# A change to a kernel

A Trainium2 kernel in raw Bass. Each change is traced through the code before it is run; then its result is given, and at the end why.

## The inputs

From the reference program:

~~~python
kernel_name = 'mk_decoder_preln_d1_seqx_r4_866df9'
~~~

The reference program's inputs, by name, type and shape:

~~~text
x: float32 [16, 256, 256]
ctx_1024: float32 [16, 256, 256]
L0_attn_ln1_w: float32 [256]
L0_attn_Wq: float32 [256, 256]
L0_attn_Wk: float32 [256, 256]
L0_attn_Wv: float32 [256, 256]
L0_attn_rel_bias: float32 [32, 16]
L0_attn_scale: float32 [16]
L0_attn_Wo: float32 [256, 256]
L0_attn_ln2_w: float32 [256]
L0_attn_W1: float32 [256, 1024]
L0_attn_W2: float32 [1024, 256]
L0_xattn_Wq: float32 [256, 256]
L0_xattn_Wk: float32 [256, 256]
L0_xattn_Wv: float32 [256, 256]
L0_xattn_Wo: float32 [256, 256]
L0_xattn_lambda_param: float32 []
L0_xattn_ln1_g: float32 [256]
L0_xattn_ln1_b: float32 [256]
L0_xattn_ln2_g: float32 [256]
L0_xattn_ln2_b: float32 [256]
L0_xattn_ffn_w1: float32 [256, 1024]
L0_xattn_ffn_b1: float32 [1024]
L0_xattn_ffn_w2: float32 [1024, 256]
L0_xattn_ffn_b2: float32 [256]
L0_ffn_scale: float32 [256]
L0_ffn_centroids: float32 [8, 256]
L0_ffn_up_w: float32 [8, 256, 1024]
L0_ffn_down_w: float32 [8, 512, 256]
~~~

## The kernel

This version passes the check below. Parts that the changes do not touch are left out, as marked.

~~~python
from contextlib import ExitStack
import numpy as np
import concourse.bass as bass
import concourse.mybir as mybir
F32 = mybir.dt.float32
F32R = mybir.dt.float32r
F16 = mybir.dt.float16
BF16 = mybir.dt.bfloat16
I32 = mybir.dt.int32
U32 = mybir.dt.uint32
ALU = mybir.AluOpType
ACT = mybir.ActivationFunctionType
AX_X = mybir.AxisListType.X
P = 128
B, S, D = 16, 256, 256
T = S // P
C = D // P
H0, D0 = 16, 16
# ... lines 19 to 24 left out
BUCKETS = 32
NT = B * T
TILES_MAX = NT + E - 1
SHARED = 22980
QUARTERS = 4
ROUTE_IN_TILE = 25
ROUTE_EXPERTS = ROUTE_IN_TILE + QUARTERS + 3
ROUTE_ALL = ROUTE_EXPERTS + 6
# ... lines 33 to 38 stand in the diff
def b_s(*heads):
    return ("score", "B", heads)
PLAN = [a_s(0, 1), a_s(2, 3), ("lengths", "C", 0), ("out", "D", 0), ("out", "D", 1), ("rows", "C", 0)]
# ... lines 42 to 45 left out
def _banks():
    out = []
    def add(banks, jobs):
        out.extend((job, banks[n % len(banks)]) for n, job in enumerate(jobs))
# ... lines 50 to 74 left out
BANKS, BANK_OF = {}, {}
# ... lines 76 to 80 left out
class Turn:
    def __init__(self, phase, k):
        self.first, self.count, self.stages = PHASES[phase]
        self.phase, self.k = phase, k
    def batch(self, stage):
        return self.k + (self.first - "PABDC".index(stage))
    def _before(self, job, counted):
        bank = [j for j in BANKS[BANK_OF[job]] if counted(j)]
        before = sum(n * sum(j[0] in st for j in bank) for _, n, st in PHASES[:self.phase])
        mine = [j for j in bank if j[0] in self.stages]
# ... lines 91 to 99 left out
def _build(nc, d, ctx):
    def sem(name):
        return ctx.enter_context(nc.semaphore(name))
    def sbuf(stack, name, shape, dt=F32):
        return stack.enter_context(nc.sbuf_tensor(name, shape, dt))
    LONE = (mybir.EngineType.Pool, mybir.EngineType.SP)
    s_passed = {e: sem(f"waits_passed_{n}") for n, e in enumerate(LONE + (mybir.EngineType.DVE,))}
    def wait(eng, s, value, lone=False):
        if isinstance(value, int):
            if value > 0:
                eng.wait_ge(s, value)
            return
        eng.wait_ge(s, value)
# ... lines 113 to 119 stand in the diff
    bank_full = [sem(f"bank_full{n}") for n in range(8)]
    bank_free = [sem(f"bank_free{n}") for n in range(8)]
    def claim(pe, turn, job):
        wait(pe, bank_free[BANK_OF[job]], turn.used(job))
        return bank[BANK_OF[job]]
    def full(eng, turn, job):
        wait(eng, bank_full[BANK_OF[job]], turn.signalled(job) + 1)
        return bank[BANK_OF[job]]
# ... lines 128 to 136 left out
    ones_r = sbuf(ctx, "ones_r", [P, P], F32R)
    mhalf = sbuf(ctx, "mhalf", [P, 64])
    expert_of = sbuf(ctx, "expert_of", [P, NT])
# ... lines 140 to 145 stand in the diff
    s_a_loaded = sem("stage_a_weights_loaded")
    s_later = sem("other_weights_loaded")
    s_exp, s_masked, s_tp2 = sem("bias_exp"), sem("bias_masked"), sem("second_maxima_read")
    s_w = sem("weights_scaled")
    s_fold = sem("bias_through_hidden_weights")
    shared = sbuf(ctx, "shared", [P, SHARED])
    def carver():
        at = [0]
        def carve(name, shape, dt=F32):
            n = int(np.prod(shape[1:]))
            words = n if dt not in (F16, BF16) else n // 2
            at[0] += words
            assert at[0] <= SHARED, f"{name} finds no room"
            view = shared[0:shape[0], at[0] - words:at[0]]
# ... lines 160 to 172 left out
    vecs = p1("vecs", [P, 6, D])
    G1, B1, G2, B2, FB2, FSC = range(6)
# ... lines 175 to 202 left out
    x1_keep2 = p1("x1_keep2", [P, T, D])
    b_f = p1("b_f", [P, T, D])
    c_n = b_f
    gain1 = p1("gain1", [P, 2, C])
    c_rows = p1("c_rows", [P, T, 2 * D])
    c_x2 = c_rows[:, :, D:]
    c_xnT = p1("c_xnT", [P, C, S])
    c_st = p1("c_st", [P, T, 6])
    c_mv = p1("c_mv", [P, T, 2])
    c_rs = p1("c_rs", [P, 2, T])
    c_mv2 = p1("c_mv2", [P, T, 2])
    c_sc = p1("c_sc", [P, 8, T])
# ... lines 215 to 219 left out
    bias_max = [b_hT[:], b_p[:].rearrange("p n t s -> p (n t) s")[:, 0:H0 // 2]]
    pa = ExitStack()
    w0qk = sbuf(pa, "w0qk", [P, C, 2 * D])
    w0v = sbuf(pa, "w0v", [P, C, D])
    w0o = sbuf(pa, "w0o", [P, C, D])
    w01 = sbuf(pa, "w01", [P, C, HID])
    w02 = sbuf(pa, "w02", [P, J, D])
    ln0 = sbuf(pa, "ln0", [P, 2, C])
    eb = sbuf(pa, "eb", [P, H0, SCOLS])
    qscale = sbuf(pa, "qscale", [P, T, 2 * H0])
    x_in = sbuf(pa, "x_in", [P, T, D])
    x_keep = sbuf(pa, "x_keep", [P, T, D])
    a_xl = sbuf(pa, "a_xl", [P, T, D])
    a_xnT = sbuf(pa, "a_xnT", [P, C, S])
    a_sq = sbuf(pa, "a_sq", [P, T, 2 * D])
    a_hat = a_sq
    a_split = sbuf(pa, "a_split", [P, T, 2 * H0, 4, D0], F16)
    a_qT = sbuf(pa, "a_qT", [P, H0 // 2, S], F16)
    a_kT = sbuf(pa, "a_kT", [P, H0 // 2, S], F16)
    a_v = sbuf(pa, "a_v", [P, T, H0, 2 * D0])
    a_p = sbuf(pa, "a_p", [P, NPA, SCOLS])
    a_yT = sbuf(pa, "a_yT", [P, C, S])
    a_hT = sbuf(pa, "a_hT", [P, J, S])
    a_st = sbuf(pa, "a_st", [P, T, 6])
    a_mv = sbuf(pa, "a_mv", [P, T, 2])
    a_sc = sbuf(pa, "a_sc", [P, 8, T])
    a_ss = sbuf(pa, "a_ss", [P, T, 2 * H0])
    a_rn = sbuf(pa, "a_rn", [P, T, 2 * H0])
    a_nw = a_split[:].rearrange("p t h s d -> p (t h s d)").bitcast(F32)[:, 0:5 * T * 2 * H0].rearrange(
        "p (n h) -> p n h", n=5)
    a_ms = sbuf(pa, "a_ms", [P, T])
    a_rz = sbuf(pa, "a_rz", [P, 2, T])
# ... lines 252 to 260 stand in the diff
        "a_p_used": H0 // GROUP, "a_rec": 3 * C, "a_ms": T, "a_rz": 2, "a_xy": 1,
        "b_loaded": 16, "b_stats": T, "b_mv": T, "b_norm": 2, "x1_kept": 1, "x1_kept2": 1, "b_xl": T, "b_hi": 2,
        "b_p_used": H1 // GROUP, "b_rec": 3 * C, "b_stats2": T, "b_mv2": T, "b_norm2": 2, "b_q": T, "b_qb2": 2,
        "c_stats": T, "c_mv": T, "c_norm": 2, "c_gain": T, "c_x2": T, "c_stats2": T,
        "c_mv2": T, "c_norms": 7, "c_xl": T, "c_xs": T, "c_rows": 2, "c_stored": 32, "c_nx": T, "c_tmp": T,
        "c_max8": T, "c_index": T, "c_expert": 1,
    }
    sig = {name: sem(name) for name in PER_BATCH}
    def after(eng, name, batch, n=None, lone=False):
        per = PER_BATCH[name]
        wait(eng, sig[name], batch * per + (per if n is None else n), lone)
    s_toep, s_tp, s_bd, s_bmax, s_eb, s_cent, s_lam, s_pe_setup, s_sc = map(sem, (
        "toeplitz_written", "toeplitz_read", "bias_by_distance", "bias_prefix_max", "eb_made",
        "centroid_norms", "lambda_chain", "pe_setup", "qscale_made"))
    def bc(ap, n):
        return ap.unsqueeze(len(ap.shape)).to_broadcast(list(ap.shape) + [n])
    def over_t(ap):
        return ap.unsqueeze(1).to_broadcast([P, T, D])
    def tok(t):
        return slice(t * P, (t + 1) * P)
    block = ctx.enter_context(nc.Block())
    ctx.enter_context(nc.allow_non_contiguous_dma(reason="a few vectors laid over partitions, once"))
    def w_view(ap):
# ... lines 284 to 298 stand in the diff
    v_loads += [(w0o[32 * j + 16 * h:32 * j + 16 * h + 16], by_head[h, j]) for h in range(2) for j in range(GROUP)]
    a_loads = [
        (w01[:], w_view(d["L0_attn_W1"])), (w02[:], w_view(d["L0_attn_W2"])),
    ]
    later_loads = [
# ... lines 304 to 307 left out
        (gain1[:, 0, :], d["L0_xattn_ln1_g"].rearrange("(c p) -> p c", p=P)),
        (gain1[:, 1, :], d["L0_xattn_ln1_b"].rearrange("(c p) -> p c", p=P)),
# ... lines 310 to 317 stand in the diff
    x_rows, skip_rows = (t.ap().rearrange("(b t p) n -> b p t n", p=P, t=T) for t in (rows_x, rows_skip))
    def of_batch(tiles, b):
        one = tiles[b:b + 1] if isinstance(b, int) else tiles[bass.ds(b, 1)]
        return one.rearrange("o p t n -> (o p) t n")
    def each(eng, body, skip=0):
        for phase, (_, count, _) in list(enumerate(PHASES))[skip:]:
# ... lines 324 to 328 left out
    s_route, s_pp, s_wmoe = map(sem, ("routing_chain", "prefixes_made", "experts_loaded"))
    pa.close()
# ... lines 331 to 368 left out
    s_iota, s_numbered = sem("iotas_made"), sem("one_hot_numbered")
    BY_TILE = {"m_loaded": 16, "m_skip": 16, "m_row": 1, "m_x": 1, "m_xT": 1, "m_up": 1, "m_silu": 1,
               "m_h": 1, "m_ht": 1, "m_hT": 1, "m_down": 1, "m_out": 1, "m_stored": 16}
    mig = [{name: sem(f"{name}{u}") for name in BY_TILE} for u in range(2)]
    def after_tile(eng, name, k, u, n=1):
        wait(eng, mig[u][name], (k + n) * BY_TILE[name])
    def phase1_over(eng):
        after(eng, "c_expert", B - 1)
        after(eng, "c_rows", B - 1)
        after(eng, "c_stored", B - 1)
    PAIRS = (TILES_MAX - 1) // 2
    H_BANK, DOWN_BANK = (6, 2), (7, 4)
    def tile_steps(eng, body):
# ... lines 382 to 385 left out
        body(PAIRS - 1, 2, TILES_MAX - 2 * PAIRS, 0)
        if TILES_MAX > 2 * PAIRS:
# ... lines 388 to 413 stand in the diff
            sp.dma_start(dst, src).then_inc(s_later, 16)
        def load_experts():
            after(sp, "b_xl", B - 1)
            for e in range(E):
                sp.dma_start(up[:, e], w_view(d["L0_ffn_up_w"][e])).then_inc(s_wmoe, 16)
                sp.dma_start(down[:, e], w_view(d["L0_ffn_down_w"][e])).then_inc(s_wmoe, 16)
        def turn(it):
            if it.first == B + 1:
                load_experts()
            if "P" in it.stages and it.first > 0:
                b = it.batch("P")
                after(sp, "a_xl", b - 1)
                after(sp, "a_kept", b - 1)
                sp.dma_start(x_in[:], of_batch(x_tiles, b)).then_inc(sig["a_loaded"], 16)
            if "A" in it.stages:
                if "B" in it.stages:
                    taken(sp, it, "B.ctx")
                sp.dma_start(c_in[:], of_batch(ctx_tiles, it.batch("A"))).then_inc(sig["b_loaded"], 16)
            if "C" in it.stages:
                b = it.batch("C")
                after(sp, "c_rows", b)
                sp.dma_start(of_batch(x_rows, b), c_rows[:, :, 0:D]).then_inc(sig["c_stored"], 16)
                sp.dma_start(of_batch(skip_rows, b), c_rows[:, :, D:]).then_inc(sig["c_stored"], 16)
        each(sp, turn)
# ... lines 438 to 449 stand in the diff
            copy(dst, src if view is None else view(src)).then_inc(e_sem(job), 1)
        def turn(it):
            A, Bb, Dd, Cc = (st in it.stages for st in "ABDC")
            a, b, dd, c = (it.batch(st) for st in "ABDC")
            if A:
                evacuate(it, "A.xn", a_xnT[:].rearrange("p c s -> p (c s)"))
            if Bb:
                evacuate(it, "B.ctx", b_ctxT[:].rearrange("p c s -> p (c s)"))
            if Dd:
# ... lines 459 to 463 left out
            def high(job, dst):
                ps = full(act, it, job)
                copy(dst[:].rearrange("p c s -> p (c s)"), ps[:]).then_inc(sig["b_hi"], 1)
# ... lines 467 to 476 left out
            if Dd:
                hidden(0)
            if A:
                for t in range(T):
                    taken(act, it, f"A.qk{t}")
                    hat = a_hat[:, t].rearrange("p (h o d) -> p h o d", o=1, d=D0)
                    for lo, hi, slots in ((0, H0, slice(0, 4, 2)), (H0, 2 * H0, slice(0, 2))):
                        copy(a_split[:, t, lo:hi, slots, :],
                             hat[:, lo:hi].to_broadcast([P, H0, 2, D0])).then_inc(sig["a_hi"], 1)
# ... lines 486 to 549 left out
        def transposed(k, u):
            after_tile(act, "m_x", k, u)
            copy(m_xT[:, u].rearrange("p c s -> p (c s)"), bank[u][:, 0:C * P]).then_inc(mig[u]["m_xT"], 1)
        def step(k, n, nxt, nxt2):
            for u in range(n):
                after_tile(act, "m_up", k, u)
                nc.scalar.activation(m_sg[:, u], bank[3 + 2 * u][:], ACT.Silu).then_inc(mig[u]["m_silu"], 1)
                after_tile(act, "m_ht", k, u)
                copy(m_hT[:, u].rearrange("p j s -> p (j s)"), bank[H_BANK[u]][:]).then_inc(mig[u]["m_hT"], 1)
# ... lines 559 to 564 left out
    def _(pool):
# ... lines 566 to 573 left out
        for m in (ident, ident16):
            const(pool.affine_select(out=m[:], in_=m[:], compare_op=ALU.not_equal, fill=1.0, base=0,
                                     pattern=[[-1, P]], channel_multiplier=1))
        const(pool.tensor_copy(ones_r[:], ones[:]))
        const(pool.memset(mhalf[:], -0.5))
        const(pool.memset(a_v[:, :, :, D0:], 1.0))
# ... lines 580 to 596 stand in the diff
            var = mv[:, :, 1]
            pool.tensor_scalar(sc[:, 0], var, eps, None, ALU.add).then_inc(sig[name], 1)
            after(pool, name, batch, 1)
            power(sc[:, 1], sc[:, 0], name)
            after(pool, name, batch, 2)
            pool.tensor_tensor(sc[:, 2], var, sc[:, 1], ALU.mult).then_inc(sig[name], 1)
            after(pool, name, batch, 3)
            pool.tensor_tensor(sc[:, 3], sc[:, 2], sc[:, 1], ALU.mult).then_inc(sig[name], 1)
            after(pool, name, batch, 4)
            pool.tensor_scalar(sc[:, 4], sc[:, 3], 1e-6, None, ALU.add).then_inc(sig[name], 1)
            after(pool, name, batch, 5)
            power(sc[:, 5], sc[:, 4], name)
            after(pool, name, batch, 6)
            if name == "a_norms":
                pool.tensor_scalar(sc[:, 6], sc[:, 4], 1e-6, None, ALU.mult).then_inc(sig[name], 1)
            else:
                pool.tensor_tensor(sc[:, 6], sc[:, 5], sc[:, 1], ALU.mult).then_inc(sig[name], 1)
        def layer(mv, rs, name, batch, eps):
            pool.tensor_scalar(rs[:, 0], mv[:, :, 1], eps, None, ALU.add).then_inc(sig[name], 1)
            after(pool, name, batch, 1)
            power(rs[:, 1], rs[:, 0], name)
# ... lines 618 to 623 stand in the diff
                after(pool, "b_q", dd)
                pool.tensor_tensor(d_q[:], b_q[:], over_t(vecs[:, G1]), ALU.mult).then_inc(sig["b_qb2"], 1)
                after(pool, "b_qb2", dd, 1)
                pool.tensor_tensor(d_q[:], d_q[:], over_t(vecs[:, B1]), ALU.add).then_inc(sig["b_qb2"], 1)
                if Cc:
# ... lines 629 to 634 stand in the diff
                    hat = a_hat[:, t].rearrange("p (h d) -> p h d", d=D0)
                    for slot in (2, 3):
                        ins = pool.tensor_tensor(a_split[:, t, H0:, slot, :], hat[:, H0:], a_split[:, t, H0:, 0, :],
                                                 ALU.subtract)
                    ins.then_inc(sig["a_lo_k"], 1)
            if Cc:
                after(pool, "c_xs", c)
                pool.tensor_tensor(c_rows[:, :, 0:D], c_rows[:, :, 0:D], over_t(vecs[:, FSC]),
                                   ALU.mult).then_inc(sig["c_rows"], 1)
                after(pool, "c_xl", c)
                pool.tensor_tensor(c_x2, c_x2, c_n[:], ALU.add).then_inc(sig["c_rows"], 1)
            if it.first == 1:
                mask_bias()
            if A:
                after(pool, "a_ms", a)
                pool.tensor_scalar(a_rz[:, 0], a_ms[:], 1.0 / D, 1e-6, ALU.mult, ALU.add).then_inc(sig["a_rz"], 1)
# ... lines 651 to 653 left out
                pool.tensor_tensor(x_keep[:], x_keep[:], a_xl[:], ALU.add).then_inc(sig["a_xy"], 1)
            if Bb:
                after(pool, "b_mv2", b)
                layer(b_mv2, b_rs2, "b_norm2", b, 1e-5)
            if "P" in it.stages:
# ... lines 659 to 669 stand in the diff
        each(pool, turn)
        phase1_over(pool)
        for io, pattern, base, by_partition in (
                (io_e, [[1, E]], 0, 0), (io_t, [[P, NT]], 0, 0), (io_i, [[1, TILES_MAX]], 0, 0), (io_n, [[1, NT]], 0, 0),
                (io_r, [[1, P]], 0, 0), (io_p, [[1, 1]], 1, 1)):
            pool.iota(io[:], pattern=pattern, base=base, channel_multiplier=by_partition,
                      allow_small_or_imprecise_dtypes=True).then_inc(s_iota, 1)
        pool.memset(ones_nt[:], 1.0).then_inc(s_iota, 1)
        pool.affine_select(out=tri[:], in_=ones[:], compare_op=ALU.is_gt, fill=0.0, base=0, pattern=[[1, P]],
                           channel_multiplier=-1).then_inc(s_iota, 1)
        pool.wait_ge(s_iota, 8)
        pool.wait_ge(s_route, ROUTE_IN_TILE)
        pool.tensor_tensor(number[:, :, 0], in_tile[:], io_n[:].unsqueeze(2).to_broadcast([P, NT, TILES_MAX]),
                           ALU.mult).then_inc(s_numbered, 1)
        def gather(dst, src, rows, name, u):
            pool.indirect_dma_start(out=dst[:, u], out_offset=None, in_=src.ap(),
# ... lines 686 to 712 left out
    def _(dve):
        tt, ts = dve.tensor_tensor, dve.tensor_scalar
        def scale_rows(w, n, loaded, value):
            dve.wait_ge(loaded, value)
            for c in range(C):
                ts(w[:, c], w[:, c], ln0[:, n, c:c + 1], None, ALU.mult).then_inc(s_w, 1)
        def scale_b_weights():
            dve.wait_ge(s_later, LATER_LOADED)
            ts(w1q[:], w1q[:], float(D1) ** -0.5, None, ALU.mult).then_inc(s_w, 1)
            dve.wait_ge(s_lam, 4)
            ts(w1o[:], w1o[:], lam[:, 0:1], None, ALU.mult).then_inc(s_w, 1)
        def fold_gain():
            dve.wait_ge(s_fold, 1)
            tt(b11[:], bank[0][:, 0:J], b11[:], ALU.add).then_inc(s_w, 1)
# ... lines 727 to 740 stand in the diff
            for t in range(T):
                after(dve, s_stats, batch, t + 1, lone=True)
                dve.bn_aggr(mv[:, t], st[:, t]).then_inc(sig[s_mv], 1)
        def shifted(out, x, mv, scale, name):
            for t in range(T):
                ts(out[:, t], x[:, t], mv[:, t, 0:1], scale[:, t:t + 1], ALU.subtract,
                   ALU.mult).then_inc(sig[name], 1)
        def normalised(it, st, n, yT):
            ps = bank[BANK_OF[f"{st}.o{n}"]]
            batch = it.batch(st)
            if st == "A":
# ... lines 752 to 758 left out
                tt(packed.rearrange("p (b h d) -> p h b d", h=2, d=D0),
                   by_head[:, :, 0:D0].rearrange("p (h b) d -> p h b d", h=2),
                   bc(few[:].rearrange("p (h b) -> p h b", h=2), D0), ALU.mult).then_inc(sig["a_rec"], 1)
                after(dve, "a_rec", batch, 3 * n + 2)
                dve.transpose(yT[:, n], packed).then_inc(sig["a_rec"], 1)
            else:
# ... lines 765 to 770 left out
                dve.transpose(r, bc(few, 32)).then_inc(sig["b_rec"], 1)
                after(dve, "b_rec", batch, 3 * n + 3)
                tt(yT[:, n], ps[:, 0:S], r, ALU.mult).then_inc(e_sem(f"B.o{n}"), 1)
        def turn(it):
# ... lines 775 to 783 stand in the diff
                    ts(c_tmp[:, t], cnorm[:], c_nx[:, t:t + 1], None, ALU.add).then_inc(sig["c_tmp"], 1)
                after(dve, "c_tmp", c)
                ps = full(dve, it, "C.dist")
                tt(c_nd[:], ps[:, 0:T * E].rearrange("p (t e) -> p t e", e=E), c_tmp[:],
                   ALU.subtract).then_inc(e_sem("C.dist"), 1)
# ... lines 789 to 795 left out
                where = slice(T * c, T * c + T) if isinstance(c, int) else bass.ds(T * c, T)
                dve.tensor_copy(expert_of[:, where], c_ix[:, :, 0]).then_inc(sig["c_expert"], 1)
            def low(job, n, lo, hi):
                after(dve, "b_hi", b, n)
                tt(lo[:].rearrange("p c s -> p (c s)"), bank[BANK_OF[job]][:],
                   hi[:].bitcast(F32).rearrange("p c s -> p (c s)"), ALU.subtract).then_inc(e_sem(job), 1)
            def inverse_lengths(a, between):
# ... lines 803 to 814 left out
                link(ts(xh, x, -0.5, None, ALU.mult), False)
                link(ts(u.bitcast(I32), x.bitcast(I32), 1, None, ALU.logical_shift_right))
                link(ts(y.bitcast(I32), u.bitcast(I32), -1.0, float(0x5f3759df), ALU.mult, ALU.add))
                for n in range(3):
                    if n == 1:
                        between()
                    link(tt(u, xh, y, ALU.mult))
                    link(tt(w, u, y, ALU.mult))
                    link(dve.scalar_tensor_tensor(y, w, 1.5, y, ALU.add, ALU.mult))
                link(tt(a_rn[:].rearrange("p t h -> p (t h)"), y, qscale[:].rearrange("p t h -> p (t h)"),
                        ALU.mult), False)
            if A:
                for t in range(T):
                    after(dve, "a_squares", a, t + 1)
                    dve.tensor_reduce(a_ss[:, t], a_sq[:, t].rearrange("p (h d) -> p h d", d=D0), AX_X,
                                      ALU.add).then_inc(sig["a_sumsq"], 1)
# ... lines 831 to 839 left out
            if A:
                after(dve, "a_rn", a)
                for t in range(T):
# ... lines 843 to 848 stand in the diff
                    dve.tensor_reduce(b_nm[:, n // 4, :, n % 4, 0:1], ps[:].rearrange("p (m s) -> p m s", s=S), AX_X,
                                      ALU.max, negate=True).then_inc(e_sem(f"B.m{n}"), 1)
            maxima(range(6))
            if A:
                for t in range(T):
                    after(dve, "a_hi", a, 2 * t + 1)
                    hat = a_hat[:, t].rearrange("p (h o d) -> p h o d", o=1, d=D0)[:, 0:H0]
                    tt(a_split[:, t, 0:H0, 1::2, :], hat.to_broadcast([P, H0, 2, D0]),
                       a_split[:, t, 0:H0, 0:1, :].to_broadcast([P, H0, 2, D0]), ALU.subtract
                       ).then_inc(sig["a_lo_q"], 1)
# ... lines 859 to 876 stand in the diff
                    nearest()
                if what == "norm":
                    normalised(it, st, n, a_yT if st == "A" else b_yT)
            if it.first == 1:
                scale_rows(w01, 1, s_a_loaded, A_LOADED)
                scale_b_weights()
            if A:
                ps = full(dve, it, "A.wo")
                tt(a_xl[:], ps[:].rearrange("p (t n) -> p t n", n=D), a_xl[:], ALU.add).then_inc(e_sem("A.wo"), 1)
            if Bb:
                ps = full(dve, it, "B.wo")
                if Dd:
                    after(dve, "b_qb2", dd)
                tt(b_q[:], ps[:].rearrange("p (t n) -> p t n", n=D), b_xl[:], ALU.add).then_inc(e_sem("B.wo"), 1)
                taken(dve, it, "B.wo")
                stats(b_q, b_st, b_mv2, "b_stats2", "b_mv2", b)
            if "P" in it.stages:
                p = it.batch("P")
                after(dve, "a_loaded", p)
                stats(x_in, a_st, a_mv, "a_stats", "a_mv", p)
            if Bb:
                after(dve, "b_norm2", b)
                shifted(b_q, b_q, b_mv2, b_rs2[:, 1], "b_q")
            if Dd:
                ps = full(dve, it, "D.out")
                after(dve, "b_qb2", dd)
                if Cc:
                    after(dve, "c_rows", c)
                tt(b_f[:], ps[:].rearrange("p (t n) -> p t n", n=D), d_q[:], ALU.add).then_inc(e_sem("D.out"), 1)
                taken(dve, it, "D.out")
                stats(b_f, c_st, c_mv, "c_stats", "c_mv", dd)
            if "P" in it.stages:
                after(dve, "a_norms", p, 2)
                if A:
# ... lines 911 to 929 stand in the diff
                after(dve, "a_rz", a)
                if Bb:
                    after(dve, "x1_kept", b)
                for t in range(T):
                    ins = dve.scalar_tensor_tensor(x1[:, t], ps[:, t * D:(t + 1) * D], a_rz[:, 1, t:t + 1],
                                                   x_keep[:, t], ALU.mult, ALU.add)
                ins.then_inc(e_sem("A.out"), 1)
                taken(dve, it, "A.out")
                stats(x1, b_st, b_mv, "b_stats", "b_mv", a)
                after(dve, "b_norm", a)
                shifted(b_xl, x1, b_mv, b_rs[:, 1], "b_xl")
            if it.first == 1:
# ... lines 942 to 951 stand in the diff
        dve.tensor_copy(bmax[:, 0:1], bd[:, P + 1:P + 2]).then_inc(s_bmax, 1)
        dve.memset(qscale[0:1, 0, 0:H0], 0.0).then_inc(s_sc, 1)
        dve.wait_ge(s_lam, 1)
        ts(lam[:, 1:2], lam[:, 1:2], 1.0, None, ALU.add).then_inc(s_lam, 1)
# ... lines 956 to 958 left out
        ts(lam[:, 0:1], lam[:, 2:3], -1.0, 1.0, ALU.mult, ALU.add).then_inc(s_lam, 1)
        dve.wait_ge(s_pe_setup, 2)
        ts(cent_t[:].rearrange("p c e -> p (c e)"), bank[1][:, 0:C * E], 2.0, None, ALU.mult).then_inc(s_cent, 1)
        dve.wait_ge(s_cent, 1)
        tt(cent_sq[:], cent_t[:], cent_t[:], ALU.mult).then_inc(s_cent, 1)
        dve.wait_ge(s_pe_setup, 3)
        ts(cnorm[:], bank[2][:, 0:E], 0.25, None, ALU.mult).then_inc(s_cent, 1)
        dve.wait_ge(s_cent, 3)
        dve.wait_ge(s_sc, 2)
# ... lines 968 to 973 stand in the diff
        phase1_over(dve)
        dve.wait_ge(s_iota, 8)
# ... lines 976 to 980 left out
        def over(ap, n, m):
            return ap.unsqueeze(1).to_broadcast([P, n, m])
        chain(tt(oh[:], bc(expert_of[:], E), over(io_e[:], NT, E), ALU.is_equal))
        dve.wait_ge(s_pp, 1)
        chain(dve.tensor_copy(r_tot[:].rearrange("p n e -> p (n e)"), bank[1][:, 0:NT * E]))
        for e in range(E):
            ins = dve.tensor_tensor_scan(r_cum[:, :, e], ones_nt[:], r_tot[:, :, e], 0.0, ALU.mult, ALU.add)
# ... lines 988 to 991 left out
        chain(tt(r_cmp[:], bc(r_cum[:, NT - 1, :], NT), over(io_t[:], E, NT), ALU.is_gt))
        chain(dve.tensor_reduce(r_nt[:], r_cmp[:], AX_X, ALU.add))
        chain(dve.tensor_tensor_scan(r_ct[:], ones_nt[:, 0:E], r_nt[:], 0.0, ALU.mult, ALU.add))
        chain(tt(r_base[:], r_ct[:], r_nt[:], ALU.subtract))
        chain(ts(r_base[:], r_base[:], float(P), None, ALU.mult))
        chain(tt(r_a[:], r_cum[:], r_tot[:], ALU.subtract))
        chain(tt(r_a[:], r_a[:], bank[0][:, 0:NT * E].rearrange("p (n e) -> p n e", e=E), ALU.add))
        chain(tt(r_a[:], r_a[:], over(r_base[:], NT, E), ALU.add))
        chain(tt(r_a[:], r_a[:], oh[:], ALU.mult))
        chain(dve.tensor_reduce(r_posf[:], r_a[:], AX_X, ALU.add))
# ... lines 1002 to 1007 left out
        for q in range(QUARTERS):
            part = slice(q * NT // QUARTERS, (q + 1) * NT // QUARTERS)
# ... lines 1010 to 1015 left out
        found = bank[2][:, 0:2 * TILES_MAX].rearrange("p (w i) -> p w i", w=2)
        chain(ts(r_id[:, 0], found[:, 1], 0.0, float(B * S + 1), ALU.is_equal, ALU.mult))
        chain(ts(r_id[:, 1], found[:, 0], float(P), -1.0, ALU.mult, ALU.add))
        chain(tt(r_id[:, 2], r_id[:, 0], found[:, 1], ALU.add))
        chain(tt(r_id[:, 2], r_id[:, 2], r_id[:, 1], ALU.add))
        chain(ts(r_id[:, 3], r_id[:, 2], float(B * S - 1), None, ALU.min))
# ... lines 1022 to 1025 left out
        def step(k, n, nxt, nxt2):
            for u in range(n):
                after_tile(dve, "m_silu", k, u)
                tt(m_h[:, u], bank[2 + 2 * u][:], m_sg[:, u], ALU.mult).then_inc(mig[u]["m_h"], 1)
            for u in range(nxt2):
                after_tile(dve, "m_loaded", k + 1, u)
                ts(m_row[:, 0, u], of_tile(3, 2 * k + 4 + u), 1.0, None, ALU.mult).then_inc(mig[u]["m_row"], 1)
            for u in range(n):
                after_tile(dve, "m_stored", k, u, 0)
                ts(m_token[:, u], of_tile(2, 2 * k + u), 1.0, None, ALU.mult)
                after_tile(dve, "m_down", k, u)
                after_tile(dve, "m_skip", k, u)
                if u < nxt:
                    ts(m_row[:, 1, u], of_tile(3, 2 * k + 2 + u), 1.0, None, ALU.mult)
                tt(m_out[:, u], bank[DOWN_BANK[u]][:, 0:D], m_skip[:, u], ALU.add).then_inc(mig[u]["m_out"], 1)
        tile_steps(dve, step)
    @block.tensor
    def _(pe):
# ... lines 1044 to 1052 stand in the diff
        pe.wait_ge(s_cent, 2)
        for c in range(C):
            ins = product(bank[2][:, 0:E], ones[:], cent_sq[:, c], c == 0, c == C - 1)
        ins.then_inc(s_pe_setup, 1)
        pe.wait_ge(s_w, C)
# ... lines 1058 to 1065 left out
        def rows_out(it, job, xT, w, of_tile=tok):
            ps = claim(pe, it, job)
            for t in range(T):
                for c in range(C):
                    ins = product(ps[:, t * D:(t + 1) * D], xT[:, c, of_tile(t)], w[:, c, :], c == 0, c == C - 1)
            ins.then_inc(f_sem(job), 1)
        def cols_out(it, job, xT, w, first_chunk):
            ps = claim(pe, it, job)
            for m in range(2):
                for c in range(C):
                    at = (first_chunk + m) * P
                    ins = product(ps[:, m * S:(m + 1) * S], w[:, c, at:at + P], xT[:, c, :], c == 0, c == C - 1)
            ins.then_inc(f_sem(job), 1)
        def scores_a(it, heads):
            rows = {n: slice(64 * (n % 2), 64 * (n % 2) + 64) for n in heads}
            ps = {n: claim(pe, it, f"A.s{n}") for n in heads}
# ... lines 1082 to 1086 left out
        def scores_b(it, heads):
            rows = {n: slice(32 * (n % 4), 32 * (n % 4) + 32) for n in heads}
            ps = {n: claim(pe, it, f"B.s{n}") for n in heads}
            for kt in range(T):
                at = slice(kt * S, (kt + 1) * S)
# ... lines 1092 to 1099 left out
        def weigh(it, st, n):
            if st == "A":
# ... lines 1102 to 1106 left out
                for kt, cols in ((0, slice(0, S)), (1, slice(S, SCOLS))):
                    at = slice(par * S, par * S + cols.stop - cols.start)
# ... lines 1109 to 1112 left out
            else:
# ... lines 1114 to 1116 left out
                for kt in range(T):
                    for half in range(2):
                        for j in range(GROUP):
                            h = GROUP * n + j
                            lhs = ones[:, 0:D1] if half else b_v[:, kt, h * D1:(h + 1) * D1]
                            ins = product(ps[32 * j:32 * j + 32, half * S:(half + 1) * S], lhs, b_p[:, h % NPB, kt],
                                          kt == 0 and half == 0, False, skip_group_check=True,
                                          tile_position=(0, 32 * j))
                ins.then_inc(sig["b_p_used"], 1)
        def turn(it):
            A, Bb, Dd, Cc = (st in it.stages for st in "ABDC")
            a, b, dd, c = (it.batch(st) for st in "ABDC")
# ... lines 1129 to 1131 left out
            if it.first == 2:
                pe.wait_ge(s_later, LATER_LOADED)
                pe.wait_ge(s_w, 4 * C + 3)
# ... lines 1135 to 1137 left out
            if Dd:
                after(pe, "b_q", dd)
                transposes(it, "D.q", b_q)
            if A:
                taken(pe, it, "A.xn")
                for t in range(T):
                    ps = claim(pe, it, f"A.qk{t}")
                    for c_ in range(C):
                        ins = product(ps[:], a_xnT[:, c_, tok(t)], w0qk[:, c_, :], c_ == 0, c_ == C - 1)
                    ins.then_inc(f_sem(f"A.qk{t}"), 1)
            if Bb:
                taken(pe, it, "B.ctx")
# ... lines 1150 to 1156 stand in the diff
                cols_out(it, "B.q_", b_xT, w1q, 0)
            if Dd:
                taken(pe, it, "D.q")
                cols_out(it, "D.h0", b_zT, w11, 0)
            def rough(jobs):
                ps = {n: claim(pe, it, f"B.m{n}") for n in jobs}
                for m in range(C):
                    for n in jobs:
                        r = 32 * (n % 4)
                        ins = product(ps[n][:, m * S:(m + 1) * S], b_qh[r:r + 32, m, tok(n // 4)],
# ... lines 1167 to 1172 left out
            if Bb:
                rows_out(it, "B.v", b_ctxT, w1v)
                rough((4, 5))
            if Dd:
# ... lines 1177 to 1179 left out
            if Dd:
                cols_out(it, "D.h2", b_zT, w11, 4)
            for t in range(T):
                if A:
                    for n, name in enumerate(("q", "k")):
                        after(pe, f"a_lo_{name}", a, t + 1)
                        ps = claim(pe, it, f"A.{name}{t}")[:].bitcast(F16)
                        for g in range(H0 // 2):
                            h = n * H0 + 2 * g
                            ins = nc.tensor.transpose(
                                ps[:, g * P:(g + 1) * P],
                                a_split[:, t, h:h + 2].rearrange("p h s d -> p (h s d)"), ident16[:])
# ... lines 1192 to 1201 stand in the diff
                ps = claim(pe, it, "B.max")
                for m in range(C):
                    for t in range(T):
# ... lines 1205 to 1211 left out
            def out_eighth(n):
                if n == 0:
                    claim(pe, it, "D.out")
                t, ps = n // 4, bank[BANK_OF["D.out"]]
                for j in range(2 * (n % 4), 2 * (n % 4) + 2):
                    if t == 0 and j % 2 == 0:
                        taken(pe, it, f"D.h{j // 2}")
                    ins = product(ps[:, t * D:(t + 1) * D], b_hT[:, j, tok(t)], w12[:, j, :], j == 0, j == J - 1)
# ... lines 1220 to 1263 left out
            if A:
                taken(pe, it, "A.z")
                if it.first == 1:
                    pe.wait_ge(s_a_loaded, A_LOADED)
                    pe.wait_ge(s_w, 3 * C)
# ... lines 1269 to 1277 left out
            if it.first == 1:
                pe.wait_ge(s_later, LATER_LOADED)
# ... lines 1280 to 1284 left out
                pe.wait_ge(s_w, 3 * C + 3)
# ... lines 1286 to 1289 left out
        product(bank[1][:, 0:NT * E], ones[:], flat).then_inc(s_pp, 1)
# ... lines 1291 to 1307 left out
        def step(k, n, nxt, nxt2):
            expert = []
            for u in range(n):
                i = 2 * k + u
                at = tile_expert[0:1, i:i + 1] if isinstance(i, int) else tile_expert[0:1, bass.ds(i, 1)]
# ... lines 1313 to 1362 left out
def bucket_onehot():
# ... lines 1364 to 1369 left out
def kernel(**inputs):
# ... lines 1371 to 1382 left out
    d["bucket_onehot"] = nc.dram_tensor("in_bucket_onehot", a.shape, F32, kind="ExternalInput").ap()
# ... lines 1384 to 1387 left out
~~~

## The check

Each version is built for the chip and then run in the instruction-level simulator with its race detector on. The run must end, and the outputs must be finite and agree with the reference within bounds. A version can fail by a data race, a semaphore race, a deadlock, NaN or inf, wrong values, a read of memory that it has not written, or a refusal by the build. The simulator fills memory that was never written with NaN and refuses most reads of bytes that still belong to an earlier tile.

## Change 1, to the kernel above

~~~diff
--- before.py
+++ after.py
@@ -33,6 +33,7 @@
 RN_STEPS = 15
 SCOLS = S + P + 1
 GROUP = 4
+COPIES = P // H0
 NPA, NPB = 8, 6
 def a_s(*heads):
     return ("score", "A", heads)
@@ -113,7 +114,7 @@
         if lone or eng.engine in LONE:
             eng.sem_inc(s_passed[eng.engine], 1)
     toep = nc.dram_tensor("toep", (H0, P, 3 * P), F32, kind="Internal")
-    mrow = nc.dram_tensor("mrow", (H0, S), F32, kind="Internal")
+    mrow = nc.dram_tensor("mrow", (H0, COPIES, S), F32, kind="Internal")
     rows_x = nc.dram_tensor("rows_x", (B * S, D), F32, kind="Internal")
     rows_skip = nc.dram_tensor("rows_skip", (B * S, D), F32, kind="Internal")
     bank = [ctx.enter_context(nc.psum_tensor(f"bank{n}", [P, 512], F32)) for n in range(8)]
@@ -140,6 +141,9 @@
     sorted_row = sbuf(ctx, "sorted_row", [P, TILES_MAX], U32)
     tile_expert = sbuf(ctx, "tile_expert", [P, 64], I32)
     s_const = sem("const_made")
+    s_bias = sem("bias_tables_loaded")
+    s_relb = sem("bias_table_scaled")
+    s_mrow = sem("maxima_written")
     s_setup_dma = sem("setup_loaded")
     s_qk = sem("qk_weights_loaded")
     s_v = sem("v_and_o_weights_loaded")
@@ -252,9 +256,9 @@
     flat_h = a_hT[:].rearrange("p j s -> p (j s)")
     onehot = flat_h[0:BUCKETS, 0:S]
     relb = sbuf(pa, "relb", [BUCKETS, H0])
-    sc16 = sbuf(pa, "sc16", [H0, 1])
-    bd = flat_h[0:H0, S:S + 3 * P]
-    bmax = flat_h[0:H0, S + 3 * P:2 * S + 3 * P]
+    bd = flat_h[:, S:S + 3 * P]
+    bmax = flat_h[:, S + 3 * P:2 * S + 3 * P]
+    relb_rows = flat_h[0:BUCKETS, 2 * S + 3 * P:2 * S + 4 * P].rearrange("b (h g) -> b h g", g=COPIES)
     PER_BATCH = {
         "a_loaded": 16, "a_stats": T, "a_mv": T, "a_norms": 7, "a_xl": T, "a_kept": 1,
         "a_squares": T, "a_sumsq": T, "a_rn": RN_STEPS, "a_hi": 2 * T, "a_lo_q": T, "a_lo_k": T, "a_p": H0,
@@ -284,15 +288,14 @@
         return ap.rearrange("(c p) n -> p c n", p=P)
     def on_all(ap):
         return ap.rearrange("(o n) -> o n", o=1).to_broadcast([P, ap.shape[0]])
+    bias_loads = [(onehot, d["bucket_onehot"]), (relb[:], d["L0_attn_rel_bias"])]
+    bias_loads += [(qscale[:, t, 0:H0], on_all(d["L0_attn_scale"])) for t in range(T)]
     setup_loads = [
-        (onehot, d["bucket_onehot"]), (relb[:], d["L0_attn_rel_bias"]),
-        (sc16[:], d["L0_attn_scale"].rearrange("(h o) -> h o", o=1)),
         (lam[:, 0:1], d["L0_xattn_lambda_param"].to_broadcast([P, 1])),
         (cent[:], d["L0_ffn_centroids"]),
         (ln0[:, 0, :], d["L0_attn_ln1_w"].rearrange("(c p) -> p c", p=P)),
         (ln0[:, 1, :], d["L0_attn_ln2_w"].rearrange("(c p) -> p c", p=P)),
     ]
-    setup_loads += [(qscale[:, t, 0:H0], on_all(d["L0_attn_scale"])) for t in range(T)]
     qk_loads = [(w0qk[:, :, 0:D], w_view(d["L0_attn_Wq"])), (w0qk[:, :, D:], w_view(d["L0_attn_Wk"]))]
     by_head = d["L0_attn_Wo"].rearrange("(c h j d) n -> h j d c n", c=C, h=2, d=D0)
     v_loads = [(w0v[:], w_view(d["L0_attn_Wv"]))]
@@ -310,8 +313,8 @@
     ]
     later_loads += [(vecs[:, n, :], on_all(d[name])) for n, name in enumerate((
         "L0_xattn_ln1_g", "L0_xattn_ln1_b", "L0_xattn_ln2_g", "L0_xattn_ln2_b", "L0_xattn_ffn_b2", "L0_ffn_scale"))]
-    ALL_LOADED, QK_LOADED, V_LOADED, A_LOADED, LATER_LOADED = (
-        16 * len(loads) for loads in (setup_loads, qk_loads, v_loads, a_loads, later_loads))
+    BIAS_LOADED, ALL_LOADED, QK_LOADED, V_LOADED, A_LOADED, LATER_LOADED = (
+        16 * len(loads) for loads in (bias_loads, setup_loads, qk_loads, v_loads, a_loads, later_loads))
     CONSTS = 9
     x_tiles = d["x"].rearrange("b (t p) n -> b p t n", p=P)
     ctx_tiles = d["ctx_1024"].rearrange("b (t p) n -> b p t n", p=P)
@@ -388,26 +391,20 @@
             body(PAIRS, 1, 0, 0)
     @block.sync
     def _(sp):
+        for dst, src in bias_loads:
+            sp.dma_start(dst, src).then_inc(s_bias, 16)
         sp.dma_start(x_in[:], of_batch(x_tiles, 0)).then_inc(sig["a_loaded"], 16)
         for dst, src in setup_loads:
             sp.dma_start(dst, src).then_inc(s_setup_dma, 16)
         for dst, src in qk_loads:
             sp.dma_start(dst, src).then_inc(s_qk, 16)
         sp.wait_ge(s_bd, 2)
-        sp.dma_start(toep.ap(), bd.unsqueeze(1).to_broadcast([H0, P, 3 * P])).then_inc(s_toep, 16)
-        sp.wait_ge(s_bmax, 2)
-        for t in range(T):
-            sp.dma_start(mrow.ap()[:, tok(t)], bmax[:, tok(T - 1 - t)]).then_inc(s_toep, 16)
-        for dst, src in v_loads:
-            sp.dma_start(dst, src).then_inc(s_v, 16)
-        sp.wait_ge(s_toep, 48)
+        by_row = toep.ap().rearrange("h (g i) m -> (h g) i m", g=COPIES)
+        sp.dma_start(by_row, bd.unsqueeze(1).to_broadcast([P, P // COPIES, 3 * P])).then_inc(s_toep, 16)
+        sp.wait_ge(s_toep, 16)
         for t in range(T):
             shifted = bass.AP(tensor=toep, offset=P + (T - 1 - t) * P, ap=[[3 * P - 1, P], [3 * P * P, H0], [1, P]])
             sp.dma_start(eb[:, :, tok(t)], shifted).then_inc(s_tp, 16)
-        maxima = mrow.ap().rearrange("(o h) q -> o h q", o=1)
-        for half, loaded in enumerate((s_tp, s_tp2)):
-            sp.dma_start(bias_max[half], maxima[:, half * 8:(half + 1) * 8, :].to_broadcast([P, 8, S])
-                         ).then_inc(loaded, 16)
         for dst, src in a_loads:
             sp.dma_start(dst, src).then_inc(s_a_loaded, 16)
         for dst, src in later_loads:
@@ -438,12 +435,23 @@
     @block.scalar
     def _(act):
         copy = nc.scalar.copy
+        for dst, src in v_loads:
+            nc.scalar.dma_start(dst, src).then_inc(s_v, 16)
+        act.wait_ge(s_bmax, 2)
+        by_row = mrow.ap().rearrange("h g q -> (h g) q")
+        for t in range(T):
+            nc.scalar.dma_start(by_row[:, tok(t)], bmax[:, tok(T - 1 - t)]).then_inc(s_mrow, 16)
         act.wait_ge(s_setup_dma, ALL_LOADED)
         nc.scalar.activation(lam[:, 1:2], lam[:, 0:1], ACT.Exp, scale=-1.0).then_inc(s_lam, 1)
+        act.wait_ge(s_mrow, 16 * T)
+        maxima = mrow.ap()[:, 0].rearrange("(o h) q -> o h q", o=1)
+        for half in range(2):
+            nc.scalar.dma_start(bias_max[half], maxima[:, half * 8:(half + 1) * 8, :].to_broadcast([P, 8, S])
+                                ).then_inc(s_tp2, 16)
         def bias_exp():
-            for half in range(2):
-                act.wait_ge(s_eb, 2 * half + 2)
-                part = eb[:, 8 * half:8 * half + 8, 0:S + P]
+            for q in range(H0 // GROUP):
+                act.wait_ge(s_eb, 2 * q + 2)
+                part = eb[:, GROUP * q:GROUP * q + GROUP, 0:S + P]
                 nc.scalar.activation(part, part, ACT.Exp).then_inc(s_exp, 1)
         def evacuate(it, job, dst, view=None):
             src = full(act, it, job)[:]
@@ -580,17 +588,18 @@
         const(pool.memset(b_nm[:], 0.0))
         assert done[0] == CONSTS
         def mask_bias():
-            for half in range(2):
-                pool.wait_ge(s_exp, half + 1)
+            for q in range(H0 // GROUP):
+                pool.wait_ge(s_exp, q + 1)
+                heads = slice(GROUP * q, GROUP * q + GROUP)
                 for at in (P, S):
-                    part = eb[:, 8 * half:8 * half + 8, at:at + P]
+                    part = eb[:, heads, at:at + P]
                     pool.affine_select(out=part, in_=part, compare_op=ALU.is_gt, fill=0.0, base=0,
-                                       pattern=[[0, 8], [1, P]], channel_multiplier=-1).then_inc(s_masked, 1)
-            pool.wait_ge(s_masked, 4)
-            pool.memset(eb[:, :, P:SCOLS:S], 1.0).then_inc(s_masked, 1)
+                                       pattern=[[0, GROUP], [1, P]], channel_multiplier=-1).then_inc(s_masked, 1)
+                pool.wait_ge(s_masked, 3 * q + 2)
+                pool.memset(eb[:, heads, P:SCOLS:S], 1.0).then_inc(s_masked, 1)
             pool.wait_ge(s_later, LATER_LOADED)
             pool.tensor_tensor(vecs[:, B1], vecs[:, B1], vecs[:, FB2], ALU.add).then_inc(s_masked, 1)
-            pool.wait_ge(s_masked, 6)
+            pool.wait_ge(s_masked, 3 * H0 // GROUP + 1)
         def power(out, in_, name):
             pool.tensor_tensor(out, in_, mhalf[:, 0:out.shape[-1]], ALU.pow).then_inc(sig[name], 1)
         def layer_then_rms(mv, sc, name, batch, eps):
@@ -618,6 +627,9 @@
         def turn(it):
             A, Bb, Dd, Cc = (st in it.stages for st in "ABDC")
             a, b, dd, c = (it.batch(st) for st in "ABDC")
+            if Cc:
+                after(pool, "c_mv", c)
+                layer(c_mv, c_rs, "c_norm", c, 1e-5)
             if Dd:
                 if Cc:
                     after(pool, "c_stats", c)
@@ -629,6 +641,9 @@
                     after(pool, "c_x2", c)
                 after(pool, "x1_kept", dd)
                 pool.tensor_tensor(x1_keep2[:], x1_keep[:], over_t(vecs[:, B2]), ALU.add).then_inc(sig["x1_kept2"], 1)
+            if Cc:
+                after(pool, "c_mv2", c)
+                layer_then_rms(c_mv2, c_sc, "c_norms", c, 1e-5)
             if A:
                 for t in range(T):
                     after(pool, "a_hi", a, 2 * t + 2)
@@ -659,11 +674,6 @@
                 p = it.batch("P")
                 after(pool, "a_mv", p)
                 layer_then_rms(a_mv, a_sc, "a_norms", p, 1e-5)
-            if Dd:
-                after(pool, "c_mv", dd)
-                layer(c_mv, c_rs, "c_norm", dd, 1e-5)
-                after(pool, "c_mv2", dd)
-                layer_then_rms(c_mv2, c_sc, "c_norms", dd, 1e-5)
             if A:
                 after(pool, "b_mv", a)
                 layer(b_mv, b_rs, "b_norm", a, 1e-5)
@@ -727,14 +737,15 @@
             for c in range(C):
                 ts(w11[:, c], w11[:, c], gain1[:, 0, c:c + 1], None, ALU.mult).then_inc(s_w, 1)
         def subtract_maxima():
-            for half in range(2):
-                dve.wait_ge(s_tp, 48)
-                if half == 1:
-                    dve.wait_ge(s_tp2, 16)
-                heads = slice(8 * half, 8 * half + 8)
-                tt(eb[:, heads, S:S + P], eb[:, heads, P:S], bias_max[half][:, :, 0:P], ALU.subtract).then_inc(s_eb, 1)
-                dve.wait_ge(s_eb, 2 * half + 1)
-                tt(eb[:, heads, 0:S], eb[:, heads, 0:S], bias_max[half], ALU.subtract).then_inc(s_eb, 1)
+            dve.wait_ge(s_tp, 16 * T)
+            for q in range(H0 // GROUP):
+                if q % 2 == 0:
+                    dve.wait_ge(s_tp2, 16 * (q // 2 + 1))
+                heads = slice(GROUP * q, GROUP * q + GROUP)
+                top = bias_max[q // 2][:, GROUP * (q % 2):GROUP * (q % 2) + GROUP]
+                tt(eb[:, heads, S:S + P], eb[:, heads, P:S], top[:, :, 0:P], ALU.subtract).then_inc(s_eb, 1)
+                dve.wait_ge(s_eb, 2 * q + 1)
+                tt(eb[:, heads, 0:S], eb[:, heads, 0:S], top, ALU.subtract).then_inc(s_eb, 1)
         def stats(x, st, mv, s_stats, s_mv, batch):
             for t in range(T):
                 dve.bn_stats(st[:, t], x[:, t]).then_inc(sig[s_stats], 1)
@@ -775,9 +786,16 @@
             A, Bb, Dd, Cc = (st in it.stages for st in "ABDC")
             a, b, dd, c = (it.batch(st) for st in "ABDC")
             if Cc:
-                after(dve, "c_norms", c)
-                shifted(c_rows[:, :, 0:D], c_x2, c_mv2, c_sc[:, 6], "c_xs")
-                shifted(c_n, c_x2, c_mv2, c_sc[:, 1], "c_xl")
+                after(dve, "c_norm", c)
+                for t in range(T):
+                    dve.scalar_tensor_tensor(b_f[:, t], b_f[:, t], c_mv[:, t, 0:1], vecs[:, G2], ALU.subtract,
+                                             ALU.mult).then_inc(sig["c_gain"], 1)
+                after(dve, "c_stored", c - 1)
+                after(dve, "x1_kept2", c)
+                for t in range(T):
+                    after(dve, "c_gain", c, t + 1)
+                    dve.scalar_tensor_tensor(c_x2[:, t], b_f[:, t], c_rs[:, 1, t:t + 1], x1_keep2[:, t], ALU.mult,
+                                             ALU.add).then_inc(sig["c_x2"], 1)
             def nearest():
                 after(dve, "c_nx", c)
                 for t in range(T):
@@ -843,6 +861,9 @@
                     ps = bank[BANK_OF[f"A.qk{t}"]]
                     tt(a_hat[:, t].rearrange("p (h d) -> p h d", d=D0), ps[:].rearrange("p (h d) -> p h d", d=D0),
                        bc(a_rn[:, t], D0), ALU.mult).then_inc(e_sem(f"A.qk{t}"), 1)
+            if Cc:
+                after(dve, "c_x2", c)
+                stats(c_x2, c_st, c_mv2, "c_stats2", "c_mv2", c)
             def maxima(jobs):
                 for n in jobs if Bb else ():
                     ps = full(dve, it, f"B.m{n}")
@@ -859,18 +880,21 @@
             maxima((6, 7))
             if it.first == 1:
                 subtract_maxima()
-                scale_rows(w0v, 0, s_v, V_LOADED)
+            if Cc:
+                after(dve, "c_norms", c)
+                shifted(c_rows[:, :, 0:D], c_x2, c_mv2, c_sc[:, 6], "c_xs")
+                shifted(c_n, c_x2, c_mv2, c_sc[:, 1], "c_xl")
             if A:
                 for t in range(T):
                     ps = full(dve, it, f"A.q{t}")
                     dve.tensor_copy(a_qT[:, :, tok(T - 1 - t)], ps[:].bitcast(F16).rearrange("p (g s) -> p g s", s=P)
                                     ).then_inc(e_sem(f"A.q{t}"), 1)
-            if it.first == 1:
-                dve.wait_ge(s_masked, 5)
             for what, st, n in PLAN:
                 if st not in it.stages:
                     continue
                 for n_ in n if (what, st) == ("score", "A") else ():
+                    if it.first == 1 and n_ % GROUP == 0:
+                        dve.wait_ge(s_masked, 3 * (n_ // GROUP) + 3)
                     taken(dve, it, f"A.s{n_}")
                     tt(a_p[:, n_ % NPA], a_p[:, n_ % NPA], eb[:, n_], ALU.mult).then_inc(sig["a_p"], 1)
                 if what == "expert":
@@ -911,19 +935,6 @@
                     taken(dve, it, "A.z")
                     after(dve, "a_xy", a)
                 shifted(a_xl, x_in, a_mv, a_sc[:, 1], "a_xl")
-            if Dd:
-                after(dve, "c_norm", dd)
-                for t in range(T):
-                    dve.scalar_tensor_tensor(b_f[:, t], b_f[:, t], c_mv[:, t, 0:1], vecs[:, G2], ALU.subtract,
-                                             ALU.mult).then_inc(sig["c_gain"], 1)
-                after(dve, "c_stored", dd - 1)
-                after(dve, "x1_kept2", dd)
-                for t in range(T):
-                    after(dve, "c_gain", dd, t + 1)
-                    dve.scalar_tensor_tensor(c_x2[:, t], b_f[:, t], c_rs[:, 1, t:t + 1], x1_keep2[:, t], ALU.mult,
-                                             ALU.add).then_inc(sig["c_x2"], 1)
-                after(dve, "c_x2", dd)
-                stats(c_x2, c_st, c_mv2, "c_stats2", "c_mv2", dd)
             if A:
                 ps = full(dve, it, "A.out")
                 after(dve, "a_xy", a)
@@ -942,10 +953,11 @@
                 fold_gain()
         dve.memset(bd, 0.0).then_inc(s_bd, 1)
         dve.memset(qscale[:, :, H0:], 1.0).then_inc(s_sc, 1)
-        dve.wait_ge(s_setup_dma, ALL_LOADED)
+        dve.wait_ge(s_bias, BIAS_LOADED)
+        tt(relb_rows, bc(relb[:], COPIES), bc(qscale[0:BUCKETS, 0, 0:H0], COPIES), ALU.mult).then_inc(s_relb, 1)
         dve.wait_ge(s_bd, 1)
         dve.wait_ge(s_pe_setup, 1)
-        ts(bd[:, P:P + S], bank[0][0:H0, 0:S], sc16[:, 0:1], None, ALU.mult).then_inc(s_bd, 1)
+        dve.tensor_copy(bd[:, P:P + S], bank[0][:, 0:S]).then_inc(s_bd, 1)
         dve.wait_ge(s_bd, 2)
         dve.tensor_tensor_scan(bmax[:, 1:S], bd[:, P + 1:P + S], bd[:, P + 1:P + S], -3.0e38, ALU.max,
                                ALU.max).then_inc(s_bmax, 1)
@@ -968,6 +980,7 @@
         dve.wait_ge(s_qk, QK_LOADED)
         for c in range(C):
             ts(w0qk[:, c], w0qk[:, c], ln0[:, 0, c:c + 1], None, ALU.mult).then_inc(s_w, 1)
+        scale_rows(w0v, 0, s_v, V_LOADED)
         dve.wait_ge(s_const, CONSTS)
         turn(Turn(0, 0))
         each(dve, turn, skip=1)
@@ -1044,9 +1057,10 @@
         mm = nc.tensor.matmul
         def product(out, lhsT, rhs, first=True, last=True, **kw):
             return mm(out, lhsT=lhsT, rhs=rhs, start=first, stop=last, **kw)
+        pe.wait_ge(s_relb, 1)
+        product(bank[0][:, 0:S], relb_rows.rearrange("b h g -> b (h g)"), onehot).then_inc(s_pe_setup, 1)
         pe.wait_ge(s_setup_dma, ALL_LOADED)
         pe.wait_ge(s_const, CONSTS)
-        product(bank[0][0:H0, 0:S], relb[:], onehot).then_inc(s_pe_setup, 1)
         for c in range(C):
             ins = nc.tensor.transpose(bank[1][:, c * E:(c + 1) * E], cent[:, c * P:(c + 1) * P], ident[0:E, 0:E])
         ins.then_inc(s_pe_setup, 1)
@@ -1150,7 +1164,10 @@
                 cols_out(it, "B.k", b_ctxT, w1k, 0)
                 after(pe, "b_xl", b)
                 transposes(it, "B.x", b_xl)
-            if A and it.first > 1:
+            if A:
+                if it.first == 1:
+                    pe.wait_ge(s_v, V_LOADED)
+                    pe.wait_ge(s_w, 2 * C)
                 rows_out(it, "A.v", a_xnT, w0v)
             if Bb:
                 taken(pe, it, "B.x")
@@ -1192,10 +1209,6 @@
                         ins.then_inc(f_sem(f"A.{name}{t}"), 1)
             if Dd:
                 cols_out(it, "D.h3", b_zT, w11, 6)
-            if it.first == 1:
-                pe.wait_ge(s_v, V_LOADED)
-                pe.wait_ge(s_w, 2 * C)
-                rows_out(it, "A.v", a_xnT, w0v)
             if Bb:
                 for n in (4, 5, 6, 7):
                     taken(pe, it, f"B.m{n}")
~~~

### Trace

1. The diff, in order.
- `COPIES = P // H0` is 8. `mrow` becomes [16, 8, 256].
- New semaphores: `s_bias`, `s_relb`, `s_mrow`.
- `sc16` goes. `bd` and `bmax` take 128 partitions. `relb_rows` is a view of `flat_h`.
- Loads split: `bias_loads` on `s_bias`, the rest on `s_setup_dma`.
- SP: one spread `toep` store on `s_toep`; `mrow`, `v_loads` and `bias_max` traffic leaves this queue.
- ACT: issues `v_loads` (`s_v`), `mrow` stores (`s_mrow`), two `bias_max` loads (both on `s_tp2`); exponentials by quarters.
- Pool: masks by quarters; `c_norm` and `c_norms` move into stage C.
- DVE: `subtract_maxima` by quarters; `c_gain`, `c_x2`, `c_stats2` move into stage C; `c_xs` and `c_xl` come later; `relb_rows` product; `w0v` scaling earlier.
- PE: the bank 0 product becomes 128 rows; `A.v` sits in one place.

2. Do the `flat_h` views collide? `onehot` is words 0 to 255, `bd` 256 to 639, `bmax` 640 to 895, `relb_rows` 896 to 1023. `b_hT[:, j]` and `cols_out(... w11, 6)` show eight hidden chunks, and J chunks of S words give 2048. The views are disjoint and fit.

3. Who fills `relb_rows`, and is its product legal? DVE waits `s_bias` for `BIAS_LOADED` (4 loads, 64, the full total), which covers `relb`, `qscale` and `onehot`. The operands broadcast to [32,16,8], all SBUF starting at partition 0. `s_relb` 1 releases PE, whose K is 32, M 128, N 256: 1 KiB of bank 0. Row h*8+g carries head h. The later `memset(qscale[0:1, 0, 0:H0], 0.0)` stands behind `s_pe_setup` 1, itself behind `s_relb`, so partition 0 is read first. Scaling before a one-hot sum gives the same values to rounding.

4. Does `toep` get every row? `h (g i) m -> (h g) i m` has g=8, i=16, with strides that merge because 8*16 is P. Source and destination are [128, 16, 384]. Partition 0 writes head 0 rows 0 to 15; partition 9 writes head 1 rows 16 to 31; partition 127 writes head 15 rows 112 to 127. SP waits `s_toep` 16, the sole DMA on it, before reading back.

5. Can ACT hang at `act.wait_ge(s_bmax, 2)`? DVE needs `s_bias` from SP, then `s_pe_setup` 1 from PE, which needs only `s_relb`. None needs ACT. DVE's later `s_lam` 1 comes after ACT leaves that wait, and SP issues the setup loads without depending on ACT. No cycle. The dropped DVE wait on `s_setup_dma` is replaced for `ln0` through `s_lam` 1, which ACT posts after `ALL_LOADED`.

6. `mrow`: ACT stores both halves (T = 2), waits `s_mrow` 32, the full total, then loads `mrow.ap()[:, 0]`. The contents are ordered.

7. The consumer of those loads. ACT runs, for half 0 and half 1 with no wait between:
`nc.scalar.dma_start(bias_max[half], ...).then_inc(s_tp2, 16)`.
Both are in flight on one semaphore. DVE runs `if q % 2 == 0: dve.wait_ge(s_tp2, 16 * (q // 2 + 1))`: at q=0 it waits 16, at q=2 it waits 32. Does 16 mean that half 0 has landed? Sixteen engine completions arrive as separate +1s. With 12 from half 0 and 4 from half 1 the count is 16, while shares of `bias_max[0]` are missing. The Trainium skill (DMA page) states exactly this: with two DMAs in flight on one semaphore a wait for the first can pass early, filled by the second one's engines, and one issuing queue does not order completions.

8. Does another wait in front of q=0 cover it? `dve.wait_ge(s_tp, 16 * T)` counts 32 from the two `eb` loads on SP only; nothing from ACT's loads reaches it. The old code had half 0 on `s_tp` to 48, its full total, and half 1 on `s_tp2` alone, so no partial sum was ever waited on. At q=2 the value 32 is complete and safe. At q=0 and q=1, `top` reads `bias_max[0]` unordered with its load. This one stays open: the wait for 16 can be met by different increments.

9. `s_eb` and `s_exp`: DVE posts 2 per quarter, and ACT waits 2, 4, 6, 8. The first subtraction reads columns P to S before the second overwrites them, with `s_eb` 2q+1 between. Counts agree.

10. `s_masked`: two selects, a wait at 3q+2, one memset; q=0 gives 3, q=3 gives 12, the vector sum 13, matching `3 * H0 // GROUP + 1`. DVE waits 3, 6, 9, 12 at heads 0, 4, 8, 12. Column P overlaps the first select and stands behind its wait; column 384 is untouched by both selects.

11. Weight order: `s_w` reaches C after `w0qk`, 2C after `w0v`, now ahead of the turns. PE's first `A.v` waits 2C, which DVE posts without needing turn 1. `V_LOADED` is a full total.

12. Stage C. `c_mv` for batch c is made at the end of the previous turn's stage D. Pool runs `layer`, DVE waits `c_norm`, then builds `c_x2` after `c_stored` c-1 and `x1_kept2` c. Pool overwrites `x1_keep2` only after `after(pool, "c_x2", c)`. `c_mv2` goes to Pool, `c_norms` back, then `c_xs` and `c_xl`. `b_f`, also `c_n`, is rewritten by `D.out` after `c_rows` c. Reuse is covered. PE's stage C transposes are left out, so whether PE waits for `c_xl` before the `B.m6` and `B.m7` products is not visible.

13. Weighing. The first fault met is in setup at DVE's `s_tp2` wait for 16, before any stage C work. The failure is a semaphore race, with a possible stale read of `bias_max[0]` as its consequence. A late `c_xl` blocking PE is a lesser, unseen risk. The forecast is that the race detector stops this version on `s_tp2`.

Verdict before the run: it fails with a semaphore race (chance of passing: 14 in 100).

### Result

The version failed with a semaphore race.

~~~text
SemaphoreRace: DVE (I-1771) waits for semaphore $130 second_maxima_read >= 16, which can be met by Activation (I-194) (incremented it to 16) and also by Activation (I-195) (incremented it to 32): on hardware the wait may pass after either.
~~~

## Trying a fix

Step 7 found this fault: Activation's I-194 and I-195 are its two `bias_max` loads, both on `second_maxima_read`, and DVE's I-1771 is its wait for 16. Each half needs its own complete total; `s_mrow`, idle after ACT's wait for 32, can carry half 0.

~~~diff
--- before.py
+++ after.py
@@ -446,7 +446,7 @@
         act.wait_ge(s_mrow, 16 * T)
         maxima = mrow.ap()[:, 0].rearrange("(o h) q -> o h q", o=1)
-        for half in range(2):
+        for half, loaded in enumerate((s_mrow, s_tp2)):
             nc.scalar.dma_start(bias_max[half], maxima[:, half * 8:(half + 1) * 8, :].to_broadcast([P, 8, S])
-                                ).then_inc(s_tp2, 16)
+                                ).then_inc(loaded, 16)
         def bias_exp():
             for q in range(H0 // GROUP):
@@ -741,5 +741,5 @@
             for q in range(H0 // GROUP):
                 if q % 2 == 0:
-                    dve.wait_ge(s_tp2, 16 * (q // 2 + 1))
+                    dve.wait_ge(*((s_mrow, 16 * (T + 1)), (s_tp2, 16))[q // 2])
                 heads = slice(GROUP * q, GROUP * q + GROUP)
                 top = bias_max[q // 2][:, GROUP * (q % 2):GROUP * (q % 2) + GROUP]
~~~

ACT issues half 0 only after `s_mrow` has reached 32, so that increment cannot fill the earlier wait. DVE then waits for 48, the whole total, at q=0, and for 16, the whole total of `s_tp2`, at q=2. No semaphore is added and the quarters stay. The main remaining risk is the moved stage C: a left-out PE wait for `c_xl` could stand ahead of `B.m6` and `B.m7`. That keeps the chance below certainty. Chance of passing: 77 in 100.

The patched version passed the check.

The run confirms that the fault is cured in the simulator; the patched version was not run on a chip. Both waits now name complete totals: 48 on `s_mrow`, 16 on `s_tp2`. No overlap or part of the change is given up, but `s_mrow` now counts both stores and a load. Waiting for 32 on `s_tp2` at q = 0 would also mend it, at the price of holding the first two quarters for half 1.

## Why change 1 failed

The deciding rule comes from the Trainium skill's DMA page: a DMA's increment of 16 counts engines that finish independently, so a wait identifies a transfer only when no other transfer in flight can fill its count. Before the change, half 0 was awaited at the full 48 of `s_tp`, and half 1 alone used `s_tp2`. A chip can be harmed: the page records stale reads from this sharing on trn2.

The trace in hindsight. The forecast before the first run was right, and for the right cause. Steps 7 and 8 decided it, and both hold. The counts recompute for the failing version: `s_tp2` totals 32, `s_masked` ends at 13, `s_mrow` at 32, `BIAS_LOADED` at 64. In the patched version `s_mrow` ends at 48 and `s_tp2` at 16. Its third increment on `s_mrow` is ordered after ACT's wait for 32, so that wait stays unambiguous. Step 12 rested partly on left-out PE lines; the patched version keeps that stage C code unchanged and ends, which settles the open doubt about a late `c_xl` blocking PE, as far as the simulator shows.

To carry over. When a change moves DMAs onto one shared completion semaphore, check each wait below the total of the DMAs in flight: it does not identify which transfer landed, even when one queue issued them in order.
